# A change to a kernel

A Trainium2 kernel in Tile for eight cores. Each change is traced through the code before it is run; then its result is given, and at the end why.

## The inputs

From the reference program:

~~~python
kernel_name = 'mk_recurrent_d1_jaxref_r8_dbb3de'
_drawn_inputs = setup_float32
def setup_float32(seed: int=0):
    np.random.seed(seed)
    _w = jnp.asarray
    def _L0_attn_setup():
        import jax, jax.numpy as jnp
        import numpy as np
        D_MODEL, NUM_HEADS, D_HEAD, SEQ, BATCH = (128, 16, 64, 512, 1)
        key = jax.random.key(0)
        ks = jax.random.split(key, 5)
        scale = 1.0 / np.sqrt(D_MODEL)
        x = jax.random.normal(ks[0], (BATCH, SEQ, D_MODEL), dtype=jnp.float32)
        W_K = jax.random.normal(ks[1], (NUM_HEADS, D_HEAD, D_MODEL), dtype=jnp.float32) * scale
        W_Q = jax.random.normal(ks[2], (NUM_HEADS, D_HEAD, D_MODEL), dtype=jnp.float32) * scale
        W_V = jax.random.normal(ks[3], (NUM_HEADS, D_HEAD, D_MODEL), dtype=jnp.float32) * scale
        W_O = jax.random.normal(ks[4], (D_MODEL, NUM_HEADS * D_HEAD), dtype=jnp.float32) * scale
        return {'x': x, 'W_K': W_K, 'W_Q': W_Q, 'W_V': W_V, 'W_O': W_O}
    _L0_attn_in = _L0_attn_setup()
    def _L0_ffn_setup():
        import jax, jax.numpy as jnp
        import numpy as np
        HIDDEN = 128
        INTER = 512
        key = jax.random.key(0)
        k1, k2, k3, k4, k5 = jax.random.split(key, 5)
        hidden_states = jax.random.normal(k1, (4, 256, HIDDEN), dtype=jnp.float32)
        W1 = jax.random.normal(k2, (HIDDEN, INTER), dtype=jnp.float32) * (1.0 / np.sqrt(HIDDEN))
        b1 = jax.random.normal(k3, (INTER,), dtype=jnp.float32) * 0.02
        W2 = jax.random.normal(k4, (INTER, HIDDEN), dtype=jnp.float32) * (1.0 / np.sqrt(INTER))
        b2 = jax.random.normal(k5, (HIDDEN,), dtype=jnp.float32) * 0.02
        return {'hidden_states': hidden_states, 'W1': W1, 'b1': b1, 'W2': W2, 'b2': b2}
    _L0_ffn_in = _L0_ffn_setup()
    _d = {'L0_attn_x': _L0_attn_in['x'], 'L0_attn_W_K': _L0_attn_in['W_K'], 'L0_attn_W_Q': _L0_attn_in['W_Q'], 'L0_attn_W_V': _L0_attn_in['W_V'], 'L0_attn_W_O': _L0_attn_in['W_O'], 'L0_ffn_W1': _L0_ffn_in['W1'], 'L0_ffn_b1': _L0_ffn_in['b1'], 'L0_ffn_W2': _L0_ffn_in['W2'], 'L0_ffn_b2': _L0_ffn_in['b2']}
    _x0 = _d['L0_attn_x']
    _d['L0_attn_x'] = jax.random.normal(jax.random.fold_in(jax.random.key(0), 1), (4, 1024, 128), dtype=_x0.dtype)
    del _x0
    return _d
def setup_float32(seed=0):
    import zlib
    import numpy as np
    out = dict(_drawn_inputs(seed))
    spreads = {}
    factors = {'L0_ffn_b1': 8.0, 'L0_ffn_b2': 8.0}
    for name, (base, spread) in spreads.items():
        noise = np.random.default_rng([zlib.crc32(name.encode()), seed]).standard_normal(out[name].shape)
        drawn = base * np.exp(spread * noise) if base else spread * noise
        out[name] = jnp.asarray(drawn.astype(out[name].dtype))
    for name, factor in factors.items():
        out[name] = (out[name] * factor).astype(out[name].dtype)
    return out
def setup_inputs():
    return {k: jnp.asarray(v).astype(jnp.bfloat16) for k, v in setup_float32(0).items()}
~~~

## The kernel

This version passes the check below.

~~~python
import concourse.bass as bass
from concourse import mybir
from concourse.masks import make_identity
BF = mybir.dt.bfloat16
F32 = mybir.dt.float32
ACTF = mybir.ActivationFunctionType
ALU = mybir.AluOpType
ET = mybir.EngineType
def input_shard_spec():
    return {
        "L0_attn_x": (("core_a", "core_b"), None, None),
        "L0_attn_W_K": ("hbm", None, None),
        "L0_attn_W_Q": ("hbm", None, None),
        "L0_attn_W_V": ("hbm", None, None),
        "L0_attn_W_O": (None, "hbm"),
    }
def kernel(tc, ins, outs):
    nc = tc.nc
    x, out = ins["L0_attn_x"], outs[0]
    psum = bass.MemoryType.PSUM
    with (
        tc.tile_pool(name="const", bufs=1) as cp,
        tc.tile_pool(name="work", bufs=2) as wp,
        tc.tile_pool(name="pt", bufs=14) as ptp,
        tc.tile_pool(name="ps_s", bufs=3, space=psum) as ps_s,
        tc.tile_pool(name="ps_z", bufs=1, space=psum) as ps_z,
        tc.tile_pool(name="ps_m", bufs=1, space=psum) as ps_m,
        tc.manual_schedule(engines={ET.PE, ET.Activation, ET.DVE}),
    ):
        xs = cp.tile([128, 4, 2, 128], BF, name="xs")
        xv = x[0].rearrange("(j p t) d -> p j t d", p=128, t=2)
        wq = cp.tile([128, 4, 128], BF, name="wq")
        wk = cp.tile([128, 4, 128], BF, name="wk")
        wv = cp.tile([128, 4, 128], BF, name="wv")
        wo = cp.tile([128, 4, 128], BF, name="wo")
        w1 = cp.tile([128, 4, 128], BF, name="w1")
        w2 = cp.tile([128, 4, 128], BF, name="w2")
        b1 = cp.tile([128, 4], BF, name="b1")
        b2 = cp.tile([128, 128], BF, name="b2")
        def wview(name):
            return ins[name][:, :, :].rearrange("n h d -> (n h) d").rearrange("(c p) d -> p c d", p=128)
        wkv, wqv, wvv = wview("L0_attn_W_K"), wview("L0_attn_W_Q"), wview("L0_attn_W_V")
        nc.sync.dma_start(out=xs[:, 0], in_=xv[:, 0])
        nc.sync.dma_start(out=wk[:, 0], in_=wkv[:, 0])
        nc.sync.dma_start(out=wq[:, 0], in_=wqv[:, 0])
        nc.sync.dma_start(out=xs[:, 1], in_=xv[:, 1])
        nc.sync.dma_start(out=wv[:, 0], in_=wvv[:, 0])
        nc.sync.dma_start(out=xs[:, 2], in_=xv[:, 2])
        nc.sync.dma_start(out=xs[:, 3], in_=xv[:, 3])
        for w, v in ((wk, wkv), (wq, wqv), (wv, wvv)):
            nc.sync.dma_start(out=w[:, 1:4], in_=v[:, 1:4])
        nc.sync.dma_start(out=w1[:], in_=ins["L0_ffn_W1"][:, :].rearrange("h (c i) -> h c i", c=4))
        with nc.allow_non_contiguous_dma("small bias loads"):
            nc.sync.dma_start(out=b1[:], in_=ins["L0_ffn_b1"][:].rearrange("(c i) -> i c", c=4))
            nc.sync.dma_start(out=b2[:], in_=ins["L0_ffn_b2"][:].partition_broadcast(128))
        nc.sync.dma_start(out=w2[:], in_=ins["L0_ffn_W2"][:, :].rearrange("(c i) h -> i c h", c=4))
        nc.sync.dma_start(out=wo[:], in_=ins["L0_attn_W_O"][:, :].rearrange("d (c f) -> d c f", c=4))
        nc.scalar.preload_act_table_set("exp_and_others")
        wz = cp.tile([128, 512], BF, name="wz")
        nc.vector.memset(wz[:], 0.0)
        ident = cp.tile([128, 128], BF, name="ident")
        make_identity(nc, ident[:])
        va = cp.tile([128, 8, 8, 65], BF, name="va")
        nc.gpsimd.memset(va[:, :, :, 64:65], 1.0)
        mv = cp.tile([128, 4, 2, 2], F32, name="mv")
        vpe = cp.tile([128, 4, 2], F32, name="vpe")
        cst = cp.tile([128, 2, 4, 2], F32, name="cst")
        nc.gpsimd.memset(cst[:, 0], 1e-5)
        nc.gpsimd.memset(cst[:, 1], -0.5)
        rstd = cp.tile([128, 4, 2], F32, name="rstd")
        xn = cp.tile([128, 4, 2, 128], BF, name="xn")
        xh = cp.tile([128, 4, 2, 128], F32, name="xh")
        def ln_stat(j):
            sts = []
            for t in range(2):
                st = wp.tile([128, 6], F32, name="st", bufs=8)
                nc.vector.bn_stats(out=st[:], in_=xs[:, j, t])
                sts.append(st)
            for t in range(2):
                nc.vector.bn_aggr(out=mv[:, j, t], in_=sts[t][:])
        def ln_rstd(a, b):
            nc.gpsimd.tensor_tensor(out=vpe[:, a:b], in0=mv[:, a:b, :, 1], in1=cst[:, 0, a:b], op=ALU.add)
            nc.gpsimd.tensor_tensor(out=rstd[:, a:b], in0=vpe[:, a:b], in1=cst[:, 1, a:b], op=ALU.pow)
        def ln_norm(j, eng):
            for t in range(2):
                eng.tensor_scalar(
                    out=xn[:, j, t], in0=xs[:, j, t], scalar1=mv[:, j, t, 0:1], scalar2=rstd[:, j, t : t + 1],
                    op0=ALU.subtract, op1=ALU.mult,
                )
        wkT = cp.tile([128, 4, 128], BF, name="wkT")
        wqT = cp.tile([128, 4, 128], BF, name="wqT")
        wvT = cp.tile([128, 4, 128], BF, name="wvT")
        woT = cp.tile([128, 4, 128], BF, name="woT")
        def evict(engine, dst, src):
            if engine == "act":
                nc.scalar.copy(dst, src)
            else:
                nc.vector.tensor_copy(dst, src)
        def wtrans(jobs):
            n = sum(b - a for _, _, a, b, _, _ in jobs)
            p = ps_s.tile([128, n, 128], BF, name="wtp", tag="s")
            o = 0
            for src, dst, a, b, scale, engine in jobs:
                for c in range(a, b):
                    nc.tensor.transpose(p[:, o + c - a], src[:, c], ident[:])
                if engine == "act":
                    nc.scalar.activation(dst[:, a:b], p[:, o : o + b - a], ACTF.Copy, scale=scale)
                else:
                    nc.vector.tensor_scalar(
                        out=dst[:, a:b], in0=p[:, o : o + b - a], scalar1=scale, scalar2=None, op0=ALU.mult
                    )
                o += b - a
        xnT = cp.tile([128, 1024], BF, name="xnT")
        kq = cp.tile([128, 4, 2, 1024], BF, name="kq")
        def xtrans(jj):
            p = ps_m.tile([128, 2, 128], BF, name="xtp", tag="m")
            for t in range(2):
                nc.tensor.transpose(p[:, t], xn[:, jj, t], ident[:])
            nc.vector.tensor_copy(
                xnT[:, jj * 256 : jj * 256 + 256].rearrange("d (p t) -> d t p", t=2), p[:]
            )
        def kq0(jj, e1, e2):
            p = ps_s.tile([128, 2, 256], F32, name="kq0p", tag="s")
            cols = slice(jj * 256, jj * 256 + 256)
            for k, w in enumerate((wkT, wqT)):
                nc.tensor.matmul(p[:, k], w[:, 0], xnT[:, cols], start=(k == 0), stop=(k == 1), skip_group_check=True)
            if e1 == e2:
                evict(e1, kq[:, 0, :, cols], p[:])
            else:
                evict(e1, kq[:, 0, 0, cols], p[:, 0])
                evict(e2, kq[:, 0, 1, cols], p[:, 1])
        def v0(jj, engine):
            p = ps_m.tile([128, 2, 128], F32, name="v0p", tag="m")
            for t in range(2):
                kt = 2 * jj + t
                nc.tensor.matmul(
                    p[:, t], xnT[:, kt * 128 : kt * 128 + 128], wvT[:, 0],
                    start=(t == 0), stop=(t == 1), skip_group_check=True,
                )
            evict(engine, va[:, 2 * jj : 2 * jj + 2, 0:2, 0:64], p[:].rearrange("p t (h e) -> p t h e", h=2))
        def kqproj(c, half, engine="dve"):
            p = ps_s.tile([128, 2, 512], F32, name="kqp", tag="s")
            cols = slice(half * 512, half * 512 + 512)
            for k, w in enumerate((wkT, wqT)):
                nc.tensor.matmul(p[:, k], w[:, c], xnT[:, cols], start=True, stop=True)
            evict(engine, kq[:, c, :, cols], p[:])
        def vproj(c, engine="dve"):
            p = ps_s.tile([128, 8, 128], F32, name="vp", tag="s")
            for kt in range(8):
                nc.tensor.matmul(
                    p[:, kt], xnT[:, kt * 128 : kt * 128 + 128], wvT[:, c],
                    start=(kt % 4 == 0), stop=(kt % 4 == 3), skip_group_check=True,
                )
            evict(engine, va[:, :, 2 * c : 2 * c + 2, 0:64], p[:].rearrange("p k (h e) -> p k h e", h=2))
        hT = cp.tile([128, 4, 1024], BF, name="hT")
        g = cp.tile([128, 4, 2, 128], F32, name="g")
        def ffn_h(jj):
            p = ps_s.tile([128, 4, 256], F32, name="hp", tag="s")
            cols = slice(jj * 256, jj * 256 + 256)
            for k in range(4):
                nc.tensor.matmul(p[:, k], w1[:, k], xnT[:, cols], start=(k % 2 == 0), stop=(k % 2 == 1), skip_group_check=True)
            for k in range(4):
                nc.vector.tensor_scalar(
                    out=hT[:, k, cols], in0=p[:, k], scalar1=b1[:, k : k + 1], scalar2=0.0,
                    op0=ALU.add, op1=ALU.max,
                )
        def ffn_y(jj):
            p = ps_m.tile([128, 2, 128], F32, name="yp", tag="m")
            for t in range(2):
                for k in range(4):
                    hv = hT[:, k, jj * 256 : jj * 256 + 256].rearrange("i (p t) -> i t p", t=2)
                    nc.tensor.matmul(p[:, t], hv[:, t], w2[:, k], start=(k == 0), stop=(k == 3))
            y = wp.tile([128, 2, 128], F32, name="y")
            nc.vector.tensor_tensor(out=y[:], in0=p[:], in1=b2[:].unsqueeze(1).to_broadcast([128, 2, 128]), op=ALU.add)
            th = wp.tile([128, 2, 128], F32, name="th")
            nc.scalar.activation(th[:], y[:], ACTF.Tanh, scale=0.5)
            yt = wp.tile([128, 2, 128], F32, name="yt")
            nc.gpsimd.tensor_tensor(out=yt[:], in0=th[:], in1=y[:], op=ALU.mult)
            nc.gpsimd.tensor_tensor(out=g[:, jj], in0=yt[:], in1=y[:], op=ALU.add)
        units = []
        for c in range(3):
            for jj in range(4):
                units.append((jj, c, [2 * jj, 2 * jj + 1], True))
                for k in range(0, 2 * jj, 2):
                    units.append((jj, c, [k, k + 1], False))
        for jj in range(4):
            units.append((jj, 3, [2 * jj, 2 * jj + 1], True))
        for jj in range(4):
            for k in range(0, 2 * jj, 2):
                units.append((jj, 3, [k, k + 1], False))
        n = len(units)
        avseq = []
        for c in range(4):
            for jj in range(4):
                grp = [u for u in range(n) if units[u][0] == jj and units[u][1] == c]
                grp = grp[1:] + grp[:1] if c < 3 else grp
                for i, u in enumerate(grp):
                    avseq.append((u, i == 0, i == len(grp) - 1))
        pts = {}
        def scores(u):
            jj, c, kts, diag = units[u]
            p = ps_s.tile([128, 2, 512], F32, name="sp", tag="s")
            for i, kt in enumerate(kts):
                q0 = 128 if (diag and i == 1) else 0
                w = 256 - q0
                for hh in range(2):
                    rows = slice(hh * 64, hh * 64 + 64)
                    nc.tensor.matmul(
                        p[:, hh, i * 256 : i * 256 + w],
                        kq[rows, c, 0, kt * 128 : kt * 128 + 128],
                        kq[rows, c, 1, jj * 256 + q0 : jj * 256 + 256],
                        start=(i == 0), stop=(i == 1), skip_group_check=True,
                    )
            pt = ptp.tile([128, 2, 512], BF, name="pt")
            w = 384 if diag else 512
            nc.scalar.activation(pt[:, :, 0:w], p[:, :, 0:w], ACTF.Exp, scale=0.125)
            if diag:
                v = pt[:].rearrange("p h (s q) -> p h s q", s=2)[:, :, :, 0:128]
                nc.gpsimd.affine_select(
                    out=v, in_=v, pattern=[[0, 2], [0, 2], [1, 128]], compare_op=ALU.is_ge, fill=0.0,
                    base=0, channel_multiplier=-1,
                )
            pts[u] = pt
        cur = {}
        rden = cp.tile([128, 4, 4, 2, 2], F32, name="rden")
        zsb = {}
        ztb = {}
        def av(u, first, last):
            jj, c, kts, diag = units[u]
            if first:
                cur["z"] = ps_z.tile([128, 2, 2, 65], F32, name="zp", tag="z")
            z = cur["z"]
            pt = pts.pop(u)
            st = first
            for i, kt in enumerate(kts):
                for hh in range(2):
                    for t in range(2):
                        if diag and i == 1:
                            if t == 0:
                                continue
                            lhs = pt[:, hh, 256:384]
                        else:
                            lhs = pt[:, hh, i * 256 + t * 128 : i * 256 + t * 128 + 128]
                        nc.tensor.matmul(
                            z[:, t, hh], lhs, va[:, kt, 2 * c + hh], start=st, stop=last and i == 1,
                            skip_group_check=True,
                        )
                        st = False
            if last:
                if jj == 0:
                    zsb[c] = wp.tile([128, 4, 2, 2, 64], BF, name="zs")
                r = rden[:, c, jj]
                nc.vector.reciprocal(r, z[:, :, :, 64])
                nc.vector.tensor_tensor(
                    out=zsb[c][:, jj], in0=z[:, :, :, 0:64], in1=r.unsqueeze(3).to_broadcast([128, 2, 2, 64]), op=ALU.mult
                )
        def ztrans(c, a, b):
            if a == 0:
                ztb[c] = cp.tile([128, 4, 256], BF, name=f"zt{c}")
            p = ps_m.tile([128, b - a, 2, 128], BF, name="ztp", tag="m")
            for jj in range(a, b):
                for t in range(2):
                    nc.tensor.transpose(p[:, jj - a, t], zsb[c][:, jj, t].rearrange("p h e -> p (h e)"), ident[:])
            nc.vector.tensor_copy(ztb[c][:, a:b], p[:].rearrange("p j t q -> p j (t q)"))
        def outproj(jj):
            last = jj == 3
            p = ps_m.tile([128, 2, 128], F32, name="op", tag="m")
            for t in range(2):
                for c in range(4):
                    zv = ztb[c][:, jj].rearrange("f (p t) -> f t p", t=2)
                    nc.tensor.matmul(p[:, t], zv[:, t], woT[:, c], start=(c == 0), stop=(c == 3))
            sg = wp.tile([128, 2, 128], F32, name="sg")
            nc.vector.tensor_tensor(out=sg[:], in0=p[:], in1=g[:, jj], op=ALU.mult)
            mine = wp.tile([128, 256], BF, name="mine", bufs=4)
            (nc.vector if last else nc.gpsimd).tensor_tensor(
                out=mine[:].rearrange("p (t d) -> p t d", t=2), in0=sg[:], in1=xh[:, jj], op=ALU.add
            )
            every = wp.tile([128, 8, 256], BF, name="every", bufs=4)
            with tc.collective(replica_groups=[list(range(8))], shared_outs=[every[:]], sems=1) as cc:
                (recv,) = cc.sems
                inc = cc.remote_dma_broadcast_einops(every[:], mine[:], remote_sem=recv, repeat="R p f -> S p R f")
                cc.wait_inc(recv, inc, acquire=[every[:]])
            ob = wp.tile([128, 4, 256], BF, name="ob", bufs=4)
            ev = every[:].rearrange("p (b h) f -> p b h f", h=2)
            ov = out[:, jj * 256 : jj * 256 + 256, :].rearrange("b (p t) d -> p b (t d)", t=2)
            hs = (slice(0, 2), slice(2, 4)) if last else (slice(0, 4),)
            for h in hs:
                (nc.vector if last else nc.gpsimd).tensor_tensor(out=ob[:, h], in0=ev[:, h, 0], in1=ev[:, h, 1], op=ALU.add)
                nc.sync.dma_start(out=ov[:, h], in_=ob[:, h])
        warm = ps_s.tile([128, 512], F32, name="warm", tag="s")
        for _ in range(8):
            nc.tensor.matmul(warm[:], wz[:, 0:128], wz[:], start=True, stop=True)
        ln_stat(0)
        ln_rstd(0, 1)
        ln_norm(0, nc.vector)
        wtrans([(wk, wkT, 0, 1, 1.0, "act"), (wq, wqT, 0, 1, 1.0, "act")])
        xtrans(0)
        ln_stat(1)
        ln_rstd(1, 2)
        kq0(0, "dve", "act")
        ln_norm(1, nc.gpsimd)
        ln_stat(2)
        ln_stat(3)
        ln_rstd(2, 4)
        ln_norm(2, nc.gpsimd)
        ln_norm(3, nc.gpsimd)
        nc.gpsimd.tensor_scalar(out=xh[:], in0=xs[:], scalar1=0.5, scalar2=0.0, op0=ALU.mult, op1=ALU.add)
        pre = {
            0: [lambda: xtrans(1), lambda: wtrans([(wv, wvT, 0, 1, 1.0, "dve")]), lambda: kq0(1, "act", "dve")],
        }
        fill = {
            0: [
                lambda: v0(0, "act"), lambda: xtrans(2), lambda: kq0(2, "act", "dve"),
                lambda: v0(1, "dve"), lambda: xtrans(3), lambda: kq0(3, "act", "dve"),
                lambda: v0(2, "dve"), lambda: wtrans([(wk, wkT, 1, 4, 1.0, "dve"), (wq, wqT, 1, 4, 1.0, "dve")]),
                lambda: v0(3, "dve"), lambda: kqproj(1, 0),
                lambda: wtrans([(wv, wvT, 1, 4, 1.0, "dve"), (wo, woT, 0, 4, 0.5, "dve")]), lambda: kqproj(1, 1),
            ],
            1: [lambda: vproj(1), lambda: ffn_h(0), lambda: kqproj(2, 0), lambda: ffn_h(1), lambda: kqproj(2, 1), lambda: ffn_y(0), lambda: vproj(2), lambda: ffn_y(1)],
            2: [lambda: ffn_h(2), lambda: kqproj(3, 0), lambda: ffn_h(3), lambda: kqproj(3, 1), lambda: ffn_y(2), lambda: vproj(3), lambda: ffn_y(3)],
            3: [],
        }
        sched = {
            0: 3, 1: 3, 2: 2, 3: 2, 4: 2, 5: 2, 6: 2, 7: 2, 8: 1, 9: 1,
        }
        nvis = n // 2
        ai = 0
        zq = []
        for v in range(nvis + 1):
            c = min(v // 5, 3)
            if v < nvis:
                scores(2 * v)
                if v == 0:
                    for f in pre[0]:
                        f()
                scores(2 * v + 1)
            left = 5 - v % 5
            k = sched.get(v, -(-len(fill[c]) // left))
            todo, fill[c] = fill[c][:k], fill[c][k:]
            q, zq = zq, []
            if todo:
                todo.pop(0)()
            while ai < n and avseq[ai][0] < 2 * v:
                u, first, last = avseq[ai]
                av(u, first, last)
                ai += 1
                if todo:
                    todo.pop(0)()
                if last:
                    zq.append(units[u][:2])
            for f in todo:
                f()
            for jj, c in q:
                if c < 3:
                    if jj == 3:
                        ztrans(c, 0, 4)
                else:
                    ztrans(c, jj, jj + 1)
                    outproj(jj)
        for jj, c in zq:
            ztrans(c, jj, jj + 1)
            outproj(jj)
~~~

## The check

Each version is built for the chip and then run in the instruction-level simulator with its race detector on. The run must end, and the outputs must be finite and agree with the reference within bounds. A version can fail by a data race, a semaphore race, a deadlock, NaN or inf, wrong values, a read of memory that it has not written, or a refusal by the build. The simulator fills memory that was never written with NaN and refuses most reads of bytes that still belong to an earlier tile. Tile gives a tile its slot at its first write; tiles of one tag take their slots in the order in which the code first writes them, while other ready work may be reordered; a deadlock over slots is found when the kernel is built.

## Change 1, to the kernel above

~~~diff
--- before.py
+++ after.py
@@ -1,3 +1,4 @@
+import contextlib
 import concourse.bass as bass
 from concourse import mybir
 from concourse.masks import make_identity
@@ -19,14 +20,19 @@
     x, out = ins["L0_attn_x"], outs[0]
     psum = bass.MemoryType.PSUM
     with (
+        contextlib.ExitStack() as ctx,
         tc.tile_pool(name="const", bufs=1) as cp,
         tc.tile_pool(name="work", bufs=2) as wp,
         tc.tile_pool(name="pt", bufs=14) as ptp,
         tc.tile_pool(name="ps_s", bufs=3, space=psum) as ps_s,
         tc.tile_pool(name="ps_z", bufs=1, space=psum) as ps_z,
         tc.tile_pool(name="ps_m", bufs=1, space=psum) as ps_m,
-        tc.manual_schedule(engines={ET.PE, ET.Activation, ET.DVE}),
+        tc.manual_schedule(engines={ET.PE, ET.Activation, ET.DVE, ET.Pool}),
     ):
+        every = [cp.tile([128, 8, 256], BF, name=f"every{jj}") for jj in range(4)]
+        cc = ctx.enter_context(
+            tc.collective(replica_groups=[list(range(8))], shared_outs=[e[:] for e in every], sems=4)
+        )
         xs = cp.tile([128, 4, 2, 128], BF, name="xs")
         xv = x[0].rearrange("(j p t) d -> p j t d", p=128, t=2)
         wq = cp.tile([128, 4, 128], BF, name="wq")
@@ -55,7 +61,8 @@
             nc.sync.dma_start(out=b2[:], in_=ins["L0_ffn_b2"][:].partition_broadcast(128))
         nc.sync.dma_start(out=w2[:], in_=ins["L0_ffn_W2"][:, :].rearrange("(c i) h -> i c h", c=4))
         nc.sync.dma_start(out=wo[:], in_=ins["L0_attn_W_O"][:, :].rearrange("d (c f) -> d c f", c=4))
-        nc.scalar.preload_act_table_set("exp_and_others")
+        eps = cp.tile([128, 1], F32, name="eps")
+        nc.vector.memset(eps[:], 1e-5)
         wz = cp.tile([128, 512], BF, name="wz")
         nc.vector.memset(wz[:], 0.0)
         ident = cp.tile([128, 128], BF, name="ident")
@@ -81,6 +88,10 @@
         def ln_rstd(a, b):
             nc.gpsimd.tensor_tensor(out=vpe[:, a:b], in0=mv[:, a:b, :, 1], in1=cst[:, 0, a:b], op=ALU.add)
             nc.gpsimd.tensor_tensor(out=rstd[:, a:b], in0=vpe[:, a:b], in1=cst[:, 1, a:b], op=ALU.pow)
+        def ln_rstd0():
+            nc.scalar.activation(vpe[:, 0:1], mv[:, 0:1, :, 1], ACTF.Sqrt, bias=eps[:])
+            nc.scalar.preload_act_table_set("exp_and_others")
+            nc.vector.reciprocal(rstd[:, 0:1], vpe[:, 0:1])
         def ln_norm(j, eng):
             for t in range(2):
                 eng.tensor_scalar(
@@ -262,8 +273,8 @@
                 for t in range(2):
                     nc.tensor.transpose(p[:, jj - a, t], zsb[c][:, jj, t].rearrange("p h e -> p (h e)"), ident[:])
             nc.vector.tensor_copy(ztb[c][:, a:b], p[:].rearrange("p j t q -> p j (t q)"))
+        sems = list(cc.sems)
         def outproj(jj):
-            last = jj == 3
             p = ps_m.tile([128, 2, 128], F32, name="op", tag="m")
             for t in range(2):
                 for c in range(4):
@@ -272,84 +283,94 @@
             sg = wp.tile([128, 2, 128], F32, name="sg")
             nc.vector.tensor_tensor(out=sg[:], in0=p[:], in1=g[:, jj], op=ALU.mult)
             mine = wp.tile([128, 256], BF, name="mine", bufs=4)
-            (nc.vector if last else nc.gpsimd).tensor_tensor(
+            nc.vector.tensor_tensor(
                 out=mine[:].rearrange("p (t d) -> p t d", t=2), in0=sg[:], in1=xh[:, jj], op=ALU.add
             )
-            every = wp.tile([128, 8, 256], BF, name="every", bufs=4)
-            with tc.collective(replica_groups=[list(range(8))], shared_outs=[every[:]], sems=1) as cc:
-                (recv,) = cc.sems
-                inc = cc.remote_dma_broadcast_einops(every[:], mine[:], remote_sem=recv, repeat="R p f -> S p R f")
-                cc.wait_inc(recv, inc, acquire=[every[:]])
+            inc = cc.remote_dma_broadcast_einops(every[jj][:], mine[:], remote_sem=sems[jj], repeat="R p f -> S p R f")
+            cc.wait_inc(sems[jj], inc, acquire=[every[jj][:]])
+        def finish(jj):
             ob = wp.tile([128, 4, 256], BF, name="ob", bufs=4)
-            ev = every[:].rearrange("p (b h) f -> p b h f", h=2)
+            ev = every[jj][:].rearrange("p (b h) f -> p b h f", h=2)
             ov = out[:, jj * 256 : jj * 256 + 256, :].rearrange("b (p t) d -> p b (t d)", t=2)
-            hs = (slice(0, 2), slice(2, 4)) if last else (slice(0, 4),)
-            for h in hs:
-                (nc.vector if last else nc.gpsimd).tensor_tensor(out=ob[:, h], in0=ev[:, h, 0], in1=ev[:, h, 1], op=ALU.add)
+            for h in ((slice(0, 2), slice(2, 4)) if jj == 3 else (slice(0, 4),)):
+                nc.vector.tensor_tensor(out=ob[:, h], in0=ev[:, h, 0], in1=ev[:, h, 1], op=ALU.add)
                 nc.sync.dma_start(out=ov[:, h], in_=ob[:, h])
-        warm = ps_s.tile([128, 512], F32, name="warm", tag="s")
-        for _ in range(8):
-            nc.tensor.matmul(warm[:], wz[:, 0:128], wz[:], start=True, stop=True)
+        warm = ps_z.tile([128, 512], F32, name="warm", tag="z")
+        def dummy(k):
+            for _ in range(k):
+                nc.tensor.matmul(warm[:], wz[:, 0:128], wz[:], start=True, stop=True)
+        dummy(8)
         ln_stat(0)
-        ln_rstd(0, 1)
+        ln_rstd0()
+        ln_stat(1)
+        wtrans([(wk, wkT, 0, 1, 1.0, "act"), (wq, wqT, 0, 1, 1.0, "act")])
         ln_norm(0, nc.vector)
-        wtrans([(wk, wkT, 0, 1, 1.0, "act"), (wq, wqT, 0, 1, 1.0, "act")])
+        ln_rstd(1, 2)
+        dummy(1)
         xtrans(0)
-        ln_stat(1)
-        ln_rstd(1, 2)
+        dummy(1)
+        ln_norm(1, nc.vector)
         kq0(0, "dve", "act")
-        ln_norm(1, nc.gpsimd)
         ln_stat(2)
+        xtrans(1)
+        scores(0)
         ln_stat(3)
         ln_rstd(2, 4)
-        ln_norm(2, nc.gpsimd)
+        ln_norm(2, nc.vector)
         ln_norm(3, nc.gpsimd)
+        wtrans([(wv, wvT, 0, 1, 1.0, "dve")])
+        kq0(1, "act", "act")
+        v0(0, "dve")
+        xtrans(2)
+        scores(1)
+        scores(2)
         nc.gpsimd.tensor_scalar(out=xh[:], in0=xs[:], scalar1=0.5, scalar2=0.0, op0=ALU.mult, op1=ALU.add)
-        pre = {
-            0: [lambda: xtrans(1), lambda: wtrans([(wv, wvT, 0, 1, 1.0, "dve")]), lambda: kq0(1, "act", "dve")],
-        }
-        fill = {
-            0: [
-                lambda: v0(0, "act"), lambda: xtrans(2), lambda: kq0(2, "act", "dve"),
-                lambda: v0(1, "dve"), lambda: xtrans(3), lambda: kq0(3, "act", "dve"),
-                lambda: v0(2, "dve"), lambda: wtrans([(wk, wkT, 1, 4, 1.0, "dve"), (wq, wqT, 1, 4, 1.0, "dve")]),
-                lambda: v0(3, "dve"), lambda: kqproj(1, 0),
-                lambda: wtrans([(wv, wvT, 1, 4, 1.0, "dve"), (wo, woT, 0, 4, 0.5, "dve")]), lambda: kqproj(1, 1),
-            ],
-            1: [lambda: vproj(1), lambda: ffn_h(0), lambda: kqproj(2, 0), lambda: ffn_h(1), lambda: kqproj(2, 1), lambda: ffn_y(0), lambda: vproj(2), lambda: ffn_y(1)],
-            2: [lambda: ffn_h(2), lambda: kqproj(3, 0), lambda: ffn_h(3), lambda: kqproj(3, 1), lambda: ffn_y(2), lambda: vproj(3), lambda: ffn_y(3)],
-            3: [],
-        }
-        sched = {
-            0: 3, 1: 3, 2: 2, 3: 2, 4: 2, 5: 2, 6: 2, 7: 2, 8: 1, 9: 1,
-        }
-        nvis = n // 2
-        ai = 0
+        kq0(2, "dve", "dve")
+        v0(1, "dve")
+        xtrans(3)
         zq = []
-        for v in range(nvis + 1):
-            c = min(v // 5, 3)
-            if v < nvis:
-                scores(2 * v)
-                if v == 0:
-                    for f in pre[0]:
-                        f()
-                scores(2 * v + 1)
-            left = 5 - v % 5
-            k = sched.get(v, -(-len(fill[c]) // left))
-            todo, fill[c] = fill[c][:k], fill[c][k:]
-            q, zq = zq, []
+        state = {"a": 0}
+        def avs(lim):
+            while state["a"] < n and avseq[state["a"]][0] < lim:
+                u, first, last = avseq[state["a"]]
+                av(u, first, last)
+                state["a"] += 1
+                if last:
+                    zq.append(units[u][:2])
+                yield
+        W = [
+            [lambda: kq0(3, "dve", "dve"), lambda: v0(2, "dve"), lambda: wtrans([(wk, wkT, 1, 4, 1.0, "dve"), (wq, wqT, 1, 4, 1.0, "dve")])],
+            [lambda: v0(3, "dve"), lambda: kqproj(1, 0)],
+            [lambda: wtrans([(wv, wvT, 1, 4, 1.0, "dve"), (wo, woT, 0, 4, 0.5, "dve")]), lambda: kqproj(1, 1)],
+            [lambda: vproj(1), lambda: ffn_h(0)],
+            [lambda: kqproj(2, 0), lambda: ffn_y(0)],
+            [lambda: ffn_h(1), lambda: kqproj(2, 1)],
+            [lambda: ffn_y(1), lambda: vproj(2)],
+            [lambda: ffn_h(2)],
+            [lambda: kqproj(3, 0), lambda: ffn_y(2)],
+            [lambda: ffn_h(3), lambda: kqproj(3, 1)],
+            [lambda: ffn_y(3), lambda: vproj(3)],
+        ]
+        nxt = 3
+        fin = []
+        while nxt < n or state["a"] < n:
+            todo = W.pop(0) if W else []
+            lim = nxt
+            for _ in range(2):
+                if nxt < n:
+                    scores(nxt)
+                    nxt += 1
+            q, zq[:] = list(zq), []
             if todo:
                 todo.pop(0)()
-            while ai < n and avseq[ai][0] < 2 * v:
-                u, first, last = avseq[ai]
-                av(u, first, last)
-                ai += 1
+            for _ in avs(lim):
                 if todo:
                     todo.pop(0)()
-                if last:
-                    zq.append(units[u][:2])
             for f in todo:
                 f()
+            for f in fin:
+                finish(f)
+            fin = []
             for jj, c in q:
                 if c < 3:
                     if jj == 3:
@@ -357,6 +378,10 @@
                 else:
                     ztrans(c, jj, jj + 1)
                     outproj(jj)
+                    fin.append(jj)
         for jj, c in zq:
             ztrans(c, jj, jj + 1)
             outproj(jj)
+            fin.append(jj)
+        for f in fin:
+            finish(f)
~~~

### Trace

1. The diff, in order.
 - Import of `contextlib`; `ExitStack` is entered first in the `with`.
 - `manual_schedule` gains `ET.Pool`.
 - Four `every{jj}` tiles move from `work` to `const`; one collective holds all four as `shared_outs`, with four semaphores.
 - `eps` is new; the early exp preload goes. `ln_rstd0` (ACT Sqrt, preload, DVE reciprocal) replaces Pool's pow for j=0.
 - `outproj` splits: send and wait stay, and the add and store become `finish`. `mine` and the final add move wholly to DVE.
 - `warm` moves from tag `s` to tag `z`.
 - The prologue is reordered, with `scores(0..2)` early, and a `W` table replaces `fill`/`sched`.

2. Space. `every` had 4 slots of 8·256·2 = 4096 bytes and now has 4 const tiles of 4096 bytes. `eps` adds a 4-byte row, padded. PSUM: `s` has 3 slots of 4 KiB (6 banks), `z` one, `m` one: 8 banks. `warm` is 512·4 = 2048 bytes, exactly one bank, so `z` does not grow past its bank.

3. `ln_rstd0`. `ACTF.Sqrt, bias=eps[:]` reads `mv[:, 0:1, :, 1]`, shape [128,1,2], and writes `vpe[:, 0:1]`, shape [128,1,2]. `bn_aggr` of `ln_stat(0)` wrote `mv`; `nc.vector.memset(eps[:], 1e-5)` wrote the bias. The value is 1/sqrt(var+eps), which equals the pow form. Could the wrong table be active? The Trainium skill (ScalarE: Activation LUTs) says the back end puts a load before each activation that needs one, and the explicit exp preload follows Sqrt on a manually ordered ACT. Copy, Exp and Tanh come later; the same page lists tanh and copy with the exp set. The chain closes on `nc.vector.reciprocal(rstd[:, 0:1], vpe[:, 0:1])` ahead of `ln_norm(0, nc.vector)`.

4. `warm` in `z`. The dummies write one tile, last at the `dummy(1)` after `xtrans(0)`. The first `zp` is written by `av(0)` in loop trip 0, after every dummy in PE order. Stale bits in the bank? The first matmul of a group has `start=st` true and clears the whole bank's bits. All 128 output partitions are written, so all quadrants are covered. For `jj == 0` the i=0 k-tile supplies every t, hh region before i=1 adds.

5. Prologue readers.
 - `scores(0)` is unit (0,0,[0,1],diag): `kq0(0)` precedes it.
 - `xtrans(1)` reads `xn[:,1]`: `ln_norm(1, nc.vector)` precedes it, with `rstd[:,1]` from Pool's `ln_rstd(1, 2)`.
 - `scores(1)`, `scores(2)` are units (1,0,[2,3]) and (1,0,[0,1]): `kq0(1)` precedes both.
 - `v0(0)` needs `wvT[:,0]`: the `wtrans` two lines earlier.
 - `xtrans(2)`, `xtrans(3)` follow `ln_norm(2)`, `ln_norm(3)`.

6. Loop by hand, first trips. `nxt=3`.
 - Trip 0, lim 3: scores 3, 4 (query block 2; `kq0(2)` is done). Then `kq0(3)`, av 0, `v0(2)`, av 2, the first big `wtrans`, av 1. Units 0 and 2 read k-tiles 0,1 and unit 1 reads 2,3; `v0(0)` and `v0(1)` are done.
 - Trip 1, lim 5: scores 5, 6 (block 3; `kq0(3)` done); `v0(3)`, av 4, `kqproj(1,0)` with `wkT[:,1]` ready.
 - Trip 2, lim 7: scores 7, 8; av 5, 3 (k-tiles 4,5 from `v0(2)`); `wtrans` wv/wo; `kqproj(1,1)`.
 - Trip 3, lim 9: scores 9, 10; unit 10 reads `kq[:,1]` block 0, done. `vproj(1)`, av 7, `ffn_h(0)`, av 8.
 - Trip 4, lim 11: av 9, 6, 10; unit 10 needs `vproj(1)`, done.

7. Middle trips. Unit 20 (c=2) is scored in trip 8; `kqproj(2,0)` ran in trip 4. Units 23, 24 in trip 10 need the upper half: `kqproj(2,1)` in trip 5. av 20 in trip 9 needs `vproj(2)`, trip 6. Unit 30 (c=3) in trip 13 needs `kqproj(3,0)`, trip 8; units 32, 33 need `kqproj(3,1)`, trip 9; av 30 in trip 14 needs `vproj(3)`, trip 10. All `W` entries are gone by trip 10, before `outproj(0)`, so `g` is written for all jj.

8. Last trips. Trip 14 avs 29, 26, 30. Trip 15 has q = (3,2),(0,3): `ztrans(2,0,4)`, `ztrans(3,0,1)`, `outproj(0)`, `fin=[0]`. Trip 16: av 34, 32, `finish(0)`. Trip 17: `outproj(1)` after av 35, 36, 33. Trip 18: scores 39 only, av 37, 38, `finish(1)`, `outproj(2)`. Trip 19: av 39, `finish(2)`. The tail runs `outproj(3)` and `finish(3)`. Is any block lost or finished twice? `fin = []` follows each flush in the loop, and the four blocks each appear once.

9. Deadlock, with Pool now in program order. Does any instruction need one written later, slots included?
 - `pt`, 14 slots: unit 20 reuses at worst unit 6's, consumed in trip 4; unit 30 reuses 16's, consumed in trip 9.
 - `zs`, 2 slots: `zsb[2]` first written in trip 9, `ztrans(0)` in trip 5; `zsb[3]` in trip 14, `ztrans(1)` in trip 10.
 - `st` has 8 slots for 8 tiles. `y`, `th`, `yt`, `sg` are consumed inside their own functions.
 - `m` and `z` hold one tile, evicted before the next is written. `s` tiles are evicted in the function that writes them.
 - Pool's `affine_select` for unit 0 stands before `ln_rstd(2, 4)`; it waits on Exp 0, whose inputs all precede it. No later line feeds it.
 Every dependency points backwards in program order, so no cycle forms inside a core.

10. Across cores. Each core issues broadcast jj before `cc.wait_inc(sems[jj], inc, ...)`. Core A's wait 0 needs B's send 0, which needs no data received from another core. Each semaphore carries one round, so increments of different rounds cannot meet one wait. `every[jj]` is separate per round and no local instruction writes it, so an early sender overwrites nothing. `finish(jj)` reads after the acquire of the same tile.

11. Nesting of contexts. `ctx` is entered before the pools, so the collective closes after `manual_schedule` and the pools close. What the builder does then lies in code not printed, so no fault rests on it.

12. Operand legality. DVE's `mine` and `ob` adds take SBUF inputs at partition 0. `sg` takes one PSUM input, `p`. Pool touches only SBUF: `vpe`, `xs`, `pt`, `y`, `th` and others. The store of `ob` for jj=3 keeps two halves covering batches 0–3.

13. Weighing. No certain fault emerged. The riskiest new access is DVE's read of `every[jj]` under one long collective, closed by `cc.wait_inc(sems[jj], inc, acquire=[every[jj][:]])` with its own semaphore per round. The remaining doubt is the exit order of step 11. The forecast is that the version passes.

Verdict before the run: it passes the check (chance of passing: 77 in 100).

### Result

The version passed the check.

## Why change 1 passed

A near version read memory that it had not written, or went out of bounds:

~~~text
concourse.bass_interp.WorkerFailure: Worker process crashed during simulation: 1 (exit code 1), 2 (exit code 1), 3 (exit code 1), 4 (exit code 1), 5 (exit code 1), 6 (exit code 1), 7 (exit code 1), 8 (exit code 1)
Worker 1 raised RuntimeError: Attempt to read data for sbuf tensor kq_169 (id: 34) accessed memory that's uninitialized
(The other workers' errors are in this exception's `raised`, and on stderr.)
~~~

From that version to this one:

~~~diff
--- before.py
+++ after.py
@@ -326,4 +326,7 @@
         scores(2)
         nc.gpsimd.tensor_scalar(out=xh[:], in0=xs[:], scalar1=0.5, scalar2=0.0, op0=ALU.mult, op1=ALU.add)
+        kq0(2, "dve", "dve")
+        v0(1, "dve")
+        xtrans(3)
         zq = []
         state = {"a": 0}
@@ -337,5 +340,4 @@
                 yield
         W = [
-            [lambda: kq0(2, "dve", "dve"), lambda: v0(1, "dve"), lambda: xtrans(3)],
             [lambda: kq0(3, "dve", "dve"), lambda: v0(2, "dve"), lambda: wtrans([(wk, wkT, 1, 4, 1.0, "dve"), (wq, wqT, 1, 4, 1.0, "dve")])],
             [lambda: v0(3, "dve"), lambda: kqproj(1, 0)],
~~~

The change could most easily have broken at the early `scores` calls. Each reads `kq[rows, c, 0, kt * 128 : ...]` and the query columns of its block, and that read is valid only if the `kq0` for the block stands earlier in the code. Tile takes dependencies from the order in which accesses are written, so a read placed before its only producer has nothing to wait for. That is the deciding rule; the message gives its effect.

For `c = 0`, unit 3 is `(2, 0, [4, 5], True)`. It reads keys and queries in columns 512 to 767, which only `kq0(2, ...)` writes. The loop starts at `nxt = 3` and calls `scores(nxt)` twice before `todo.pop(0)()`.

In the near version `kq0(2)` was the first entry of `W`, so trip 0 issued `scores(3)` and `scores(4)` ahead of it. The message names `kq_169` as uninitialized. The message gives no instruction; unit 3's is the first such read in the order of the code, so the read is likely unit 3's. There `scores(6)` in trip 1 also preceded `kq0(3)`.

Here `kq0(2, "dve", "dve")` stands before the loop. `W` therefore moves up one trip: `kq0(3)` runs in trip 0 and `scores(6)` in trip 1. In the kernel before the change, `kq0(2)` was in visit 0 and `scores(3)` in visit 1.

On a chip. No chip run of this version is shown, and a pass in the simulator leaves that open.

The trace in hindsight. The forecast was right. Steps 5 and 6 decided it, step 6 with "scores 3, 4 (query block 2; `kq0(2)` is done)".

Step 6 is false in "scores 5, 6 (block 3": unit 5 is `(2, 0, [2, 3], False)`, block 2; only unit 6 is block 3.

Step 9 is false in "`m` and `z` hold one tile, evicted before the next is written": `warm`, in `z`, is never read; its slot is released after its last matmul.

Step 10 treats `cc.wait_inc` as a wait in the stream. It only declares a count, and the reads of `every[jj]` in `finish` wait for it. Step 10 is also false in "no local instruction writes it": each core is one of the eight senders, so its own broadcast fills its own row of its `every[jj]`; each row still has one writer, so the conclusion stands.

Step 11 rested on unprinted exit code; the result settles that this nesting builds and runs. Step 13 named `every[jj]` as riskiest, whereas the near version failed on `kq`.

To carry over. When score calls are hoisted or a fill table is shifted against a loop that issues scores before its fill work, list for each unit the block of `kq` it reads and check that the `kq0` or `kqproj` writing it stands earlier in the code, above all for the loop's first two trips.
